# Weight and bias centering moved from the Vector engine to Scalar and GpSimd, with parameter loads moved to the Scalar queue

A Trainium2 kernel in raw Bass, reviewed for correctness before it was run.

## The reference

~~~python
import numpy as np
import jax
import jax.numpy as jnp
def _softmax(x, axis=-1):
    return jax.nn.softmax(x, axis=axis)
def _gelu(x):
    return jax.nn.gelu(x, approximate=True)
def _silu(x):
    return jax.nn.silu(x)
def _sigmoid(x):
    return jax.nn.sigmoid(x)
def _layernorm(x, axis=-1, eps=1e-05):
    m = jnp.mean(x, axis=axis, keepdims=True)
    v = jnp.var(x, axis=axis, keepdims=True)
    return (x - m) / jnp.sqrt(v + eps)
def _scatter_add(tgt, idx, src, axis=0):
    return tgt.at[idx].add(src)
def _segment_sum(src, seg, n):
    return jax.ops.segment_sum(src, seg, n)
kernel_name = 'mk_sandwich_d1_jaxref_r8_b83e02'
def setup_inputs(seed: int=0):
    np.random.seed(seed)
    _w = jnp.asarray
    def _L0_attn_setup():
        import jax, jax.numpy as jnp
        import numpy as np
        DIM = 128
        HEADS = 1
        HDIM = DIM // HEADS
        INNER = 16
        B, L = (2, 512)
        ROPE_BASE = 32.0
        def _apply_rope(x, pos, base):
            d = x.shape[-1]
            inv_freq = base ** (-jnp.arange(0, d, 2, dtype=jnp.float32) / d)
            ang = pos[:, None].astype(jnp.float32) * inv_freq
            emb = jnp.concatenate([ang, ang], axis=-1)
            cos = jnp.cos(emb)[None, :, None, :].astype(x.dtype)
            sin = jnp.sin(emb)[None, :, None, :].astype(x.dtype)
            x1, x2 = (x[..., :d // 2], x[..., d // 2:])
            rot = jnp.concatenate([-x2, x1], axis=-1)
            return x * cos + rot * sin
        key = jax.random.key(seed)
        ks = jax.random.split(key, 7)
        hidden_states = jax.random.normal(ks[0], (B, L, DIM), dtype=jnp.float32)
        Wq = jax.random.normal(ks[1], (DIM, DIM), dtype=jnp.float32) * 0.02
        Wk = jax.random.normal(ks[2], (DIM, DIM), dtype=jnp.float32) * 0.02
        fc1_w = jax.random.normal(ks[3], (INNER, 1), dtype=jnp.float32) * 0.1
        fc1_b = jax.random.normal(ks[4], (INNER,), dtype=jnp.float32) * 0.1
        fc2_w = jax.random.normal(ks[5], (DIM, INNER), dtype=jnp.float32) * 0.1
        fc2_b = jax.random.normal(ks[6], (DIM,), dtype=jnp.float32) * 0.1
        return {'hidden_states': hidden_states, 'Wq': Wq, 'Wk': Wk, 'fc1_w': fc1_w, 'fc1_b': fc1_b, 'fc2_w': fc2_w, 'fc2_b': fc2_b}
    _L0_attn_in = _L0_attn_setup()
    def _L0_ffn_setup():
        import jax, jax.numpy as jnp
        import numpy as np
        B, S, D, O, H, E, K = (4, 128, 128, 128, 256, 16, 4)
        key = jax.random.key(seed)
        ks = jax.random.split(key, 8)
        x = jax.random.normal(ks[0], (B, S, D), dtype=jnp.float32)
        w_gate = jax.random.normal(ks[1], (D, E), dtype=jnp.float32) * 0.01
        w_noise = jnp.zeros((D, E), dtype=jnp.float32)
        W1 = jax.random.normal(ks[2], (E, D, H), dtype=jnp.float32) * (1.0 / np.sqrt(D))
        b1 = jnp.zeros((E, H), dtype=jnp.float32)
        W2 = jax.random.normal(ks[3], (E, H, O), dtype=jnp.float32) * (1.0 / np.sqrt(H))
        b2 = jnp.zeros((E, O), dtype=jnp.float32)
        return {'x': x, 'w_gate': w_gate, 'w_noise': w_noise, 'W1': W1, 'b1': b1, 'W2': W2, 'b2': b2}
    _L0_ffn_in = _L0_ffn_setup()
    _d = {'L0_attn_hidden_states': _L0_attn_in['hidden_states'], 'L0_attn_Wq': _L0_attn_in['Wq'], 'L0_attn_Wk': _L0_attn_in['Wk'], 'L0_attn_fc1_w': _L0_attn_in['fc1_w'], 'L0_attn_fc1_b': _L0_attn_in['fc1_b'], 'L0_attn_fc2_w': _L0_attn_in['fc2_w'], 'L0_attn_fc2_b': _L0_attn_in['fc2_b'], 'L0_ffn_w_gate': _L0_ffn_in['w_gate'], 'L0_ffn_w_noise': _L0_ffn_in['w_noise'], 'L0_ffn_W1': _L0_ffn_in['W1'], 'L0_ffn_b1': _L0_ffn_in['b1'], 'L0_ffn_W2': _L0_ffn_in['W2'], 'L0_ffn_b2': _L0_ffn_in['b2']}
    _x0 = _d['L0_attn_hidden_states']
    _d['L0_attn_hidden_states'] = jax.random.normal(jax.random.fold_in(jax.random.key(seed), 1), (2, 2048, 128), dtype=_x0.dtype)
    del _x0
    return _d
def reference(L0_attn_hidden_states, L0_attn_Wq, L0_attn_Wk, L0_attn_fc1_w, L0_attn_fc1_b, L0_attn_fc2_w, L0_attn_fc2_b, L0_ffn_w_gate, L0_ffn_w_noise, L0_ffn_W1, L0_ffn_b1, L0_ffn_W2, L0_ffn_b2):
    def _L0_attn_ref(hidden_states, Wq, Wk, fc1_w, fc1_b, fc2_w, fc2_b):
        import jax, jax.numpy as jnp
        import numpy as np
        DIM = 128
        HEADS = 1
        HDIM = DIM // HEADS
        INNER = 16
        B, L = (2, 512)
        ROPE_BASE = 32.0
        def _apply_rope(x, pos, base):
            d = x.shape[-1]
            inv_freq = base ** (-jnp.arange(0, d, 2, dtype=jnp.float32) / d)
            ang = pos[:, None].astype(jnp.float32) * inv_freq
            emb = jnp.concatenate([ang, ang], axis=-1)
            cos = jnp.cos(emb)[None, :, None, :].astype(x.dtype)
            sin = jnp.sin(emb)[None, :, None, :].astype(x.dtype)
            x1, x2 = (x[..., :d // 2], x[..., d // 2:])
            rot = jnp.concatenate([-x2, x1], axis=-1)
            return x * cos + rot * sin
        b, l, _ = hidden_states.shape
        q = (hidden_states @ Wq.T).reshape(b, l, HEADS, HDIM).astype(jnp.bfloat16)
        k = (hidden_states @ Wk.T).reshape(b, l, HEADS, HDIM).astype(jnp.bfloat16)
        pos = jnp.arange(l)
        q = _apply_rope(q, pos, ROPE_BASE)
        k = _apply_rope(k, pos, ROPE_BASE)
        scores = jnp.einsum('bqhd,bkhd->bhqk', q.astype(jnp.float32), k.astype(jnp.float32)) / HDIM ** 0.5
        causal = jnp.tril(jnp.ones((l, l), dtype=bool))
        exp_qk = jnp.where(causal[None, None], jnp.exp(scores), 0.0)
        o = jnp.swapaxes(exp_qk.sum(axis=-1), 1, 2)
        o = jax.nn.relu(o @ fc1_w.T + fc1_b)
        return o @ fc2_w.T + fc2_b
    def _L0_ffn_ref(x, w_gate, w_noise, W1, b1, W2, b2):
        import jax, jax.numpy as jnp
        import numpy as np
        B, S, D, O, H, E, K = (4, 128, 128, 128, 256, 16, 4)
        logits = jnp.zeros((x.shape[0], x.shape[1], E), dtype=x.dtype).at[..., 1].set(100.0)
        top_vals, top_idx = jax.lax.top_k(logits, K)
        gates_k = jax.nn.softmax(top_vals, axis=-1)
        gates = jnp.einsum('bske,bsk->bse', jax.nn.one_hot(top_idx, E, dtype=x.dtype), gates_k)
        h = jax.nn.relu(jnp.einsum('bsd,edh->ebsh', x, W1) + b1[:, None, None, :])
        y = jnp.einsum('ebsh,eho->ebso', h, W2) + b2[:, None, None, :]
        out = jnp.einsum('ebso,bse->bso', y, gates)
        return out
    x = L0_attn_hidden_states
    x = x + _layernorm(_L0_attn_ref(_layernorm(x, axis=-1), L0_attn_Wq, L0_attn_Wk, L0_attn_fc1_w, L0_attn_fc1_b, L0_attn_fc2_w, L0_attn_fc2_b), axis=-1)
    x = x + _layernorm(_L0_ffn_ref(_layernorm(x, axis=-1), L0_ffn_w_gate, L0_ffn_w_noise, L0_ffn_W1, L0_ffn_b1, L0_ffn_W2, L0_ffn_b2), axis=-1)
    return x
_drawn_inputs = setup_inputs
def setup_inputs(seed=0):
    import zlib
    import numpy as np
    out = dict(_drawn_inputs(seed))
    spreads = {'L0_ffn_w_noise': (0.0, 0.1), 'L0_ffn_b1': (0.0, 0.1), 'L0_ffn_b2': (0.0, 0.1)}
    factors = {}
    for name, (base, spread) in spreads.items():
        noise = np.random.default_rng([zlib.crc32(name.encode()), seed]).standard_normal(out[name].shape)
        drawn = base * np.exp(spread * noise) if base else spread * noise
        out[name] = jnp.asarray(drawn.astype(out[name].dtype))
    for name, factor in factors.items():
        out[name] = (out[name] * factor).astype(out[name].dtype)
    return out
~~~

## The kernel before

This version passed the check below.

~~~python
import concourse.bass as bass
from concourse import mybir
from contextlib import ExitStack
F32 = mybir.dt.float32
BF16 = mybir.dt.bfloat16
ALU = mybir.AluOpType
ACT = mybir.ActivationFunctionType
AX = mybir.AxisListType
P = 128
TILES = 4
GROUP = TILES * P
HALF = P // 2
INNER = 16
BLOCK = 32
HIDDEN = 256
HC = HIDDEN // P
EXPERT = 1
EPS = 1e-5
MASKED = -1e30
SEGMENT = 1024
PER_SEG = SEGMENT // GROUP
class Signal:
    def __init__(self, ctx, nc, name, owner):
        self.owner = owner
        self.sems = {}
        self.make = lambda who: ctx.enter_context(nc.semaphore(f"{name}_{who}"))
    def sem(self, who):
        if who not in self.sems:
            self.sems[who] = self.make(who)
        return self.sems[who]
    def done(self, instruction, n):
        instruction.then_inc(self.sem(self.owner(n)), 1)
    def wait(self, engine, n):
        who = self.owner(n)
        engine.wait_ge(self.sem(who), sum(self.owner(m) == who for m in range(n + 1)))
class Chain:
    def __init__(self, engine, sem):
        self.engine, self.sem, self.n = engine, sem, 0
    def link(self, instruction):
        self.n += 1
        instruction.then_inc(self.sem, 1)
        self.engine.wait_ge(self.sem, self.n)
def segments(gb):
    return -(-(gb + 1) // PER_SEG)
GROUP_ORDER = [0, 1, 4, 5, 2, 6, 3, 7]
FRONT_CUT = {0: [2, 2]}
BACK_CUT = {7: [2, 2]}
FRONT_START = [-0.0501, 1.3311, 2.8173, 6.977, 8.3002, 11.8574, 16.3204, 22.9598, 29.3254]
FRONT_STRETCH = [0.9674, 0.9919, 1.1235, 0.8768, 0.8728, 1.0482, 1.0206, 0.9695, 1.0]
FRONT_AT = {"stat1": 0.0, "rs1": 1.8998, "norm1": 2.6356, "norm1b": 2.745, "tr1": 5.2119, "+tr1": 5.2628,
            "q": 6.068, "+q": 6.4192, "k": 6.9826, "+k": 7.4968, "swap": 10.303, "cos": 9.1731, "rope": 12.0307}
MIDDLE_START = [10.4177, 15.213, 20.1807, 25.6794, 30.6768, 36.7086, 42.8594, 49.3608, 52.9793]
MIDDLE_LASTS = [2.2872, 3.2904, 2.0, 4.4351, 5.908, 4.2631, 5.7392, 3.5926, 5.4644]
EXP_LAG = 0.3861
BACK_START = [15.003, 20.4605, 25.2532, 31.8693, 36.9232, 41.5804, 49.2414, 53.58, 57.7583]
BACK_STRETCH = [1.0086, 0.994, 1.0328, 0.9648, 0.9918, 1.0083, 0.9815, 1.0997, 0.9882]
BACK_AFTER = {"sum": 0.0585, "hT": 1.8025, "+hT": 1.8228, "fc2": 2.8994, "stat3": 3.1456, "rs3": 4.5266,
              "x1": 5.4964, "stat4": 6.1013, "rs4": 6.9293, "norm4": 8.2568, "norm4b": 8.3669, "trz": 10.5165,
              "+trz": 10.8025, "h0": 12.5937, "+h0": 12.8176, "h1": 13.8046, "+h1": 14.0617, "y": 16.868,
              "stat5": 17.5337, "rs5": 18.6609, "out": 20.8786}
DOES = {"cos": "PDPPPPDDD", "tr1": "DAAAAAAAD", "q": "ADAAAAAAD", "k": "AAAAAAAAA", "hT": "AAAAAAAAA",
        "stat3": "AAAAADAAA", "trz": "AAAADDDDD", "h0": "AADDDAADA", "h1": "AAAADAAAA", "stat5": "DDDAAAAAA",
        "norm1": "DDPDPPPDD", "norm1b": "PPPPPPDDD", "norm4": "PPDPPPPDD", "norm4b": "DDPPDDPDD"}
def cut(groups, cuts):
    units = []
    for g in groups:
        j = 0
        for n in cuts.get(g, [TILES]):
            units.append((g, j, n))
            j += n
    return units
def plan(per_batch):
    fronts = cut(GROUP_ORDER, FRONT_CUT)
    backs = cut(GROUP_ORDER, BACK_CUT)
    steps = []
    def at(t, name, *args):
        steps.append((t, len(steps), (name, *args)))
    for n, t in enumerate(FRONT_START):
        for name, after in FRONT_AT.items():
            at(t + after * FRONT_STRETCH[n], name, n)
    for m, (g, j0, tiles) in enumerate(backs):
        parts = [(j, s) for j in range(j0, j0 + tiles) for s in range(segments(g % per_batch))]
        for i, (j, s) in enumerate(parts):
            t = MIDDLE_START[m] + MIDDLE_LASTS[m] * i / len(parts)
            at(t, "scores", m, g, j, s)
            at(t + EXP_LAG, "exp", m, g, j, s)
        for name, after in BACK_AFTER.items():
            at(BACK_START[m] + after * BACK_STRETCH[m], name, m)
    order = [step for _, _, step in sorted(steps)]
    for name in {step[0] for step in order}:
        assert [s for s in order if s[0] == name] == [s for _, _, s in steps if s[0] == name], name
    return fronts, backs, order
def build(nc, x, tables, wqk_t, fc1_wb, fc2_wb, w1, b1, w2, b2, out):
    batch, length, dim = x.shape
    n_groups = batch * length // GROUP
    per_batch = length // GROUP
    fronts, backs, ORDER = plan(per_batch)
    engine_of = {"A": "act", "D": "dve", "P": "pool"}
    own = {name: (lambda n, who=who: engine_of[who[n]]) for name, who in DOES.items()}
    SCALE = 1.0 / float(dim) ** 0.5
    x_v = x.rearrange("b (g j p) d -> (b g) p j d", j=TILES, p=P)
    out_v = out.rearrange("b (g j p) d -> (b g) p j d", j=TILES, p=P)
    with ExitStack() as ctx:
        def sb(name, shape, dt):
            return ctx.enter_context(nc.sbuf_tensor(name, shape, dt))
        def sem(name):
            return ctx.enter_context(nc.semaphore(name))
        def signal(name, owner):
            return Signal(ctx, nc, name, owner if callable(owner) else lambda n: owner)
        ident = sb("ident", [P, P], F32)
        ident_b = sb("ident_b", [P, P], BF16)
        later = sb("later", [P, P], BF16)
        ones_b = sb("ones_b", [P, P], BF16)
        half_neg = sb("half_neg", [P, TILES], F32)
        table = sb("table", [P, 2, length], BF16)
        wqk = sb("wqk", [P, 2, P], F32)
        fc1 = sb("fc1", [P, 2], F32)
        fc2 = sb("fc2", [P, TILES, P], F32)
        w1_s = sb("w1_s", [P, HIDDEN], F32)
        b1_s = sb("b1_s", [P, HC], F32)
        w2_s = sb("w2_s", [P, HC, P], F32)
        b2_f = sb("b2_f", [P, P], F32)
        b2_r = sb("b2_r", [P, 2, P], F32)
        b2_h = sb("b2_h", [P, 3, P], BF16)
        b2_s = sb("b2_s", [P, TILES, P], BF16)
        means = sb("means", [P, 4], F32)
        x_s = sb("x_s", [P, n_groups, TILES, P], F32)
        xn = sb("xn", [P, 2, TILES, P], F32)
        xT = sb("xT", [P, 2, GROUP], F32)
        qk = sb("qk", [P, n_groups, 2, GROUP], BF16)
        qk_swap = sb("qk_swap", [P, n_groups, 2, GROUP], BF16)
        rot = sb("rot", [P, 2, 2, 2, GROUP], BF16)
        qk_r = sb("qk_r", [P, n_groups, 2, GROUP], BF16)
        rows = sb("rows", [P, n_groups, 2, TILES], F32)
        osum = sb("osum", [P, 2, TILES, BLOCK], F32)
        h1T = sb("h1T", [P, 2, P], F32)
        x1 = sb("x1", [P, n_groups, TILES, P], F32)
        z = sb("z", [P, 2, TILES, P], F32)
        zT = sb("zT", [P, 2, GROUP], F32)
        hid = sb("hid", [P, 2, HC, GROUP], F32)
        out_s = sb("out_s", [P, n_groups, TILES, P], F32)
        junk = sb("junk", [P, len(backs), 2, TILES, P], BF16)
        stats = sb("stats", [P, n_groups, 4, TILES, 6], F32)
        mv = sb("mv", [P, n_groups, 4, TILES, 2], F32)
        neg_mean = sb("neg_mean", [P, n_groups, TILES], F32)
        ve = sb("ve", [P, n_groups, 4, TILES], F32)
        rstd = sb("rstd", [P, n_groups, 4, TILES], F32)
        score = [ctx.enter_context(nc.psum_tensor(f"score{i}", [P, SEGMENT], F32)) for i in range(2)]
        ring = [ctx.enter_context(nc.psum_tensor(f"ring{i}", [P, GROUP], F32)) for i in range(2)]
        net = [ctx.enter_context(nc.psum_tensor(f"net{i}", [P, TILES, P], F32)) for i in range(2)]
        s_x = [sem(f"s_x{n}") for n in range(len(fronts))]
        s_table = [sem(f"s_table{c}") for c in range(per_batch)]
        s_swap = [sem(f"s_swap{n}") for n in range(len(fronts))]
        s_wqk, s_fc1, s_fc2, s_w1, s_w2, s_b2 = (sem("s_" + n) for n in ["wqk", "fc1", "fc2", "w1", "w2", "b2"])
        s_out = sem("s_out")
        s_zeroed, s_const, s_fc2c, s_b2c = (sem("s_" + n) for n in ["zeroed", "const", "fc2c", "b2c"])
        s_dve, s_pool = sem("s_dve"), sem("s_pool")
        made = {n: signal("made_" + n, "pe") for n in ["tr1", "q", "k", "scores", "hT", "fc2", "trz", "h0", "h1", "y"]}
        taken = {n: signal("taken_" + n, own[n]) for n in ["tr1", "q", "k", "hT", "trz", "h0", "h1"]}
        takes = {"+" + n: n for n in taken}
        var = {1: signal("var1", "dve"), 3: signal("var3", own["stat3"]),
               4: signal("var4", "dve"), 5: signal("var5", own["stat5"])}
        ready_r = {n: signal(f"rstd{n}", "pool") for n in [1, 3, 4, 5]}
        normed = {n: signal(n + "_done", own[n]) for n in ["norm1", "norm1b", "norm4", "norm4b"]}
        s_cos = signal("cos", own["cos"])
        s_rope = signal("roped", "dve")
        s_exp = signal("exps", "act")
        s_sums = signal("sums", "dve")
        s_x1 = signal("x1d", "dve")
        s_fin = signal("fin", "dve")
        slot = {1: 0, 3: 1, 4: 2, 5: 3}
        ring_users = [(st[0], st[1]) for st in ORDER if st[0] in taken]
        net_users = [(st[0], st[1]) for st in ORDER if st[0] in ("fc2", "y")]
        segs = [st[1:] for st in ORDER if st[0] == "scores"]
        seg_no = {st: i for i, st in enumerate(segs)}
        last_seg = [max(i for i, st in enumerate(segs) if st[0] == m) for m in range(len(backs))]
        front_of = {(g, j): n for n, (g, j0, tiles) in enumerate(fronts) for j in range(j0, j0 + tiles)}
        def ring_of(name, n):
            return ring[ring_users.index((name, n)) % 2]
        def net_of(name, n):
            return net[net_users.index((name, n)) % 2]
        block = ctx.enter_context(nc.Block())
        def load_x(eng, n):
            g, j0, tiles = fronts[n]
            eng.dma_start(x_s[:, g, j0:j0 + tiles], x_v[g][:, j0:j0 + tiles]).then_inc(s_x[n], 16)
        def load_table(eng, c):
            eng.dma_start(table[:, :, c * GROUP:(c + 1) * GROUP],
                          tables[:, :, c * GROUP:(c + 1) * GROUP]).then_inc(s_table[c], 16)
        @block.sync
        def _(eng):
            load_x(eng, 0)
            load_x(eng, 1)
            eng.dma_start(wqk[:, :, :], wqk_t).then_inc(s_wqk, 16)
            load_x(eng, 2)
            load_table(eng, 0)
            load_x(eng, 3)
            load_table(eng, 1)
            load_x(eng, 4)
            eng.wait_ge(s_zeroed, 2)
            for j in range(TILES):
                eng.dma_start(fc2[BLOCK * j:BLOCK * j + INNER + 1, j, :], fc2_wb).then_inc(s_fc2, 16)
                eng.dma_start(fc1[BLOCK * j:BLOCK * j + INNER + 1, :], fc1_wb).then_inc(s_fc1, 16)
            eng.dma_start(w1_s[:, :], w1[EXPERT]).then_inc(s_w1, 16)
            eng.dma_start(b1_s[:, :], b1[EXPERT]).then_inc(s_w1, 16)
            eng.dma_start(w2_s[:, :, :], w2[EXPERT].rearrange("(c p) o -> p c o", p=P)).then_inc(s_w2, 16)
            for part in range(3):
                eng.dma_start(b2_f[32 * part:32 * part + 1, :], b2[EXPERT:EXPERT + 1, :]).then_inc(s_b2, 16)
            late = [lambda: load_x(eng, 5), lambda: load_table(eng, 2), lambda: load_x(eng, 6),
                    lambda: load_table(eng, 3), *[lambda n=n: load_x(eng, n) for n in range(7, len(fronts))]]
            for name, n, *rest in ORDER:
                if name == "swap":
                    g, j0, tiles = fronts[n]
                    c = slice(j0 * P, (j0 + tiles) * P)
                    taken["q"].wait(eng, n)
                    taken["k"].wait(eng, n)
                    eng.dma_start(qk_swap[0:HALF, g, :, c], qk[HALF:P, g, :, c]).then_inc(s_swap[n], 16)
                    eng.dma_start(qk_swap[HALF:P, g, :, c], qk[0:HALF, g, :, c]).then_inc(s_swap[n], 16)
                    for load in late[3 * n:3 * n + 3]:
                        load()
                if name == "out":
                    g, j0, tiles = backs[n]
                    s_fin.wait(eng, n)
                    eng.dma_start(out_v[g][:, j0:j0 + tiles], out_s[:, g, j0:j0 + tiles]).then_inc(s_out, 16)
            eng.wait_ge(s_out, 16 * len(backs))
        def rope_part(n):
            g, j0, tiles = fronts[n]
            return g, slice(j0 * P, (j0 + tiles) * P), tiles * P, (g % per_batch) * GROUP + j0 * P
        def cos_product(eng, n):
            g, c, w, t0 = rope_part(n)
            eng.wait_ge(s_table[g % per_batch], 16)
            taken["q"].wait(eng, n)
            taken["k"].wait(eng, n)
            if n >= 2:
                s_rope.wait(eng, n - 2)
            if own["cos"](n) == "pool":
                for t in range(2):
                    last = eng.tensor_tensor(rot[:, n % 2, 0, t, 0:w], qk[:, g, t, c], table[:, 0, t0:t0 + w],
                                             ALU.mult)
            else:
                cos = table[:, 0, t0:t0 + w].unsqueeze(1).to_broadcast([P, 2, w])
                last = eng.tensor_tensor(rot[:, n % 2, 0, :, 0:w], qk[:, g, :, c], cos, ALU.mult)
            s_cos.done(last, n)
        def norm(eng, name, m):
            k = int(name[4])
            g, j0, tiles = fronts[m] if k == 1 else backs[m]
            src, dst, reader = (x_s, xn, "tr1") if k == 1 else (x1, z, "trz")
            if m >= 2:
                made[reader].wait(eng, m - 2)
            ready_r[k].wait(eng, m)
            for j in range(tiles // 2, tiles) if name[-1] == "b" else range(tiles // 2):
                last = eng.tensor_scalar(dst[:, m % 2, j, :], src[:, g, j0 + j, :],
                                         neg_mean[:, g, j0 + j:j0 + j + 1],
                                         rstd[:, g, slot[k], j0 + j:j0 + j + 1], ALU.add, ALU.mult)
            normed[name].done(last, m)
        @block.gpsimd
        def _(eng):
            own_chain = Chain(eng, s_pool)
            eng.memset(half_neg[:, :], -0.5)
            eng.memset(ident[:, :], 0.0)
            eng.memset(ident_b[:, :], 0.0)
            own_chain.link(eng.memset(later[:, :], 0.0))
            eng.affine_select(out=ident[:, :], in_=ident[:, :], compare_op=ALU.not_equal, fill=1.0, base=0,
                              pattern=[[-1, P]], channel_multiplier=1)
            eng.affine_select(out=ident_b[:, :], in_=ident_b[:, :], compare_op=ALU.not_equal, fill=1.0, base=0,
                              pattern=[[-1, P]], channel_multiplier=1)
            eng.affine_select(out=later[:, :], in_=later[:, :], compare_op=ALU.is_ge, fill=MASKED, base=0,
                              pattern=[[-1, P]], channel_multiplier=1).then_inc(s_const, 1)
            for name, m, *rest in ORDER:
                if name in ("rs1", "rs3", "rs4", "rs5"):
                    k = int(name[2])
                    g, j0, tiles = fronts[m] if k == 1 else backs[m]
                    t = slice(j0, j0 + tiles)
                    var[k].wait(eng, m)
                    own_chain.link(eng.tensor_scalar(ve[:, g, slot[k], t], mv[:, g, slot[k], t, 1], EPS, None, ALU.add))
                    ready_r[k].done(eng.tensor_tensor(rstd[:, g, slot[k], t], ve[:, g, slot[k], t],
                                                      half_neg[:, 0:tiles], ALU.pow), m)
                elif name in normed and own[name](m) == "pool":
                    norm(eng, name, m)
                elif name == "cos" and own["cos"](m) == "pool":
                    cos_product(eng, m)
        def take(eng, who, name, m):
            src = ring_of(name, m)
            on_act = who == "act"
            g, j0, tiles = fronts[m] if name in ("tr1", "q", "k") else backs[m]
            w = tiles * P
            def copy(dst, src):
                return eng.activation(dst, src, ACT.Copy) if on_act else eng.tensor_copy(dst, src)
            made[name].wait(eng, m)
            if name in ("tr1", "trz"):
                if m >= 2:
                    made["k" if name == "tr1" else "h1"].wait(eng, m - 2)
                ins = copy((xT if name == "tr1" else zT)[:, m % 2, 0:w], src[:, 0:w])
            elif name in ("q", "k"):
                ins = copy(qk[:, g, 0 if name == "q" else 1, j0 * P:j0 * P + w], src[:, 0:w])
            elif name == "hT":
                if m >= 2:
                    made["fc2"].wait(eng, m - 2)
                if m == 0:
                    eng.wait_ge(s_fc1, 16 * TILES)
                r = tiles * BLOCK
                ins = eng.activation(h1T[0:r, m % 2, :], src[0:r, 0:P], ACT.Relu, scale=fc1[0:r, 0:1],
                                     bias=fc1[0:r, 1:2])
            else:
                c = int(name[1])
                if m == 0:
                    eng.wait_ge(s_w1, 32)
                if m >= 2:
                    made["y"].wait(eng, m - 2)
                dst = hid[:, m % 2, c, 0:w]
                if on_act:
                    ins = eng.activation(dst, src[:, 0:w], ACT.Relu, bias=b1_s[:, c:c + 1])
                else:
                    ins = eng.tensor_scalar(dst, src[:, 0:w], b1_s[:, c:c + 1], 0.0, ALU.add, ALU.max)
            taken[name].done(ins, m)
        @block.scalar
        def _(eng):
            for name, m, *rest in ORDER:
                if name == "exp":
                    g, j, s = rest
                    i = seg_no[(m, g, j, s)]
                    width = min((g % per_batch) * GROUP + (j + 1) * P - s * SEGMENT, SEGMENT)
                    made["scores"].wait(eng, i)
                    s_exp.done(eng.activation(score[i % 2][:, 0:width], score[i % 2][:, 0:width], ACT.Exp, scale=SCALE,
                                              accum_out=rows[:, g, s, j:j + 1]), i)
                elif name in takes and own[takes[name]](m) == "act":
                    take(eng, "act", takes[name], m)
                elif name in ("stat3", "stat5") and own[name](m) == "act":
                    k = int(name[4])
                    made["fc2" if k == 3 else "y"].wait(eng, m)
                    src = net_of("fc2" if k == 3 else "y", m)
                    g, j0, tiles = backs[m]
                    for j in range(tiles):
                        last = eng.activation(junk[:, m, k // 4, j, :], src[:, j, :], ACT.Square, scale=SCALE,
                                              accum_out=mv[:, g, slot[k], j0 + j, 1:2])
                    var[k].done(last, m)
        @block.vector
        def _(eng):
            own_chain = Chain(eng, s_dve)
            eng.memset(b2_f[:, :], 0.0).then_inc(s_zeroed, 1)
            eng.memset(fc1[:, :], 0.0)
            eng.memset(fc2[:, :, :], 0.0).then_inc(s_zeroed, 1)
            def bn(k, m, src):
                g, j0, tiles = fronts[m] if k == 1 else backs[m]
                for j in range(tiles):
                    last = eng.bn_stats(stats[:, g, slot[k], j0 + j, :], src(j))
                own_chain.link(last)
                for j in range(j0, j0 + tiles):
                    last = eng.bn_aggr(mv[:, g, slot[k], j, :], stats[:, g, slot[k], j, :])
                if k == 1:
                    own_chain.link(last)
                    last = eng.tensor_scalar(neg_mean[:, g, j0:j0 + tiles],
                                             mv[:, g, slot[k], j0:j0 + tiles, 0], -1.0, None, ALU.mult)
                var[k].done(last, m)
            def setup_small():
                eng.memset(ones_b[:, :], 1.0)
                eng.memset(b2_s[:, :, :], 0.0)
                eng.wait_ge(s_fc2, 16 * TILES)
                own_chain.link(eng.reduce_sum(means[:, 0:1], fc2[:, :, :], AX.XY))
                own_chain.link(eng.tensor_scalar(means[:, 1:2], means[:, 0:1], 1.0 / P, None, ALU.mult))
                for j in range(TILES):
                    r = slice(BLOCK * j, BLOCK * (j + 1))
                    last = eng.tensor_scalar(fc2[r, j, :], fc2[r, j, :], means[r, 1:2], None, ALU.subtract)
                last.then_inc(s_fc2c, 1)
            def setup_ffn():
                eng.wait_ge(s_w2, 16)
                own_chain.link(eng.reduce_sum(means[:, 2:4], w2_s[:, :, :], AX.X))
                own_chain.link(eng.tensor_scalar(means[:, 0:2], means[:, 2:4], 1.0 / P, None, ALU.mult))
                for c in range(HC):
                    last = eng.tensor_scalar(w2_s[:, c, :], w2_s[:, c, :], means[:, c:c + 1], None, ALU.subtract)
                own_chain.link(last)
                eng.wait_ge(s_b2, 48)
                own_chain.link(eng.reduce_sum(means[:, 2:3], b2_f[:, :], AX.X))
                own_chain.link(eng.tensor_scalar(means[:, 3:4], means[:, 2:3], 1.0 / P, None, ALU.mult))
                own_chain.link(eng.tensor_scalar(b2_f[:, :], b2_f[:, :], means[:, 3:4], None, ALU.subtract))
                own_chain.link(eng.tensor_copy(b2_h[:, 0, :], b2_f[:, :]))
                own_chain.link(eng.tensor_tensor(b2_r[:, 0, :], b2_f[:, :], b2_h[:, 0, :], ALU.subtract))
                own_chain.link(eng.tensor_copy(b2_h[:, 1, :], b2_r[:, 0, :]))
                own_chain.link(eng.tensor_tensor(b2_r[:, 1, :], b2_r[:, 0, :], b2_h[:, 1, :], ALU.subtract))
                own_chain.link(eng.tensor_copy(b2_h[:, 2, :], b2_r[:, 1, :]))
                for part in range(3):
                    r = slice(32 * part, 32 * part + 1)
                    last = eng.tensor_copy(b2_s[r, :, :], b2_h[r, part:part + 1, :].to_broadcast([1, TILES, P]))
                last.then_inc(s_b2c, 1)
            def rope(n):
                g, c, w, t0 = rope_part(n)
                s_cos.wait(eng, n)
                eng.wait_ge(s_swap[n], 32)
                sin = table[:, 1, t0:t0 + w].unsqueeze(1).to_broadcast([P, 2, w])
                own_chain.link(eng.tensor_tensor(rot[:, n % 2, 1, :, 0:w], qk_swap[:, g, :, c], sin, ALU.mult))
                s_rope.done(eng.tensor_tensor(qk_r[:, g, :, c], rot[:, n % 2, 0, :, 0:w], rot[:, n % 2, 1, :, 0:w],
                                              ALU.add), n)
            def row_sums(m):
                g, j0, tiles = backs[m]
                s_exp.wait(eng, last_seg[m])
                if m >= 2:
                    made["hT"].wait(eng, m - 2)
                dst = osum[:, m % 2, 0:tiles, :]
                parts = [rows[:, g, s, j0:j0 + tiles].unsqueeze(2).to_broadcast([P, tiles, BLOCK]) for s in range(2)]
                if segments(g % per_batch) == 2:
                    s_sums.done(eng.tensor_tensor(dst, parts[0], parts[1], ALU.add), m)
                else:
                    s_sums.done(eng.tensor_copy(dst, parts[0]), m)
            def add_net(k, m, dst, prev):
                g, j0, tiles = backs[m]
                bank = net_of("fc2" if k == 3 else "y", m)
                ready_r[k].wait(eng, m)
                for j in range(tiles):
                    last = eng.scalar_tensor_tensor(dst[:, g, j0 + j, :], bank[:, j, :],
                                                    rstd[:, g, slot[k], j0 + j:j0 + j + 1], prev[:, g, j0 + j, :],
                                                    ALU.mult, ALU.add)
                return last
            for name, m, *rest in ORDER:
                if name == "stat1":
                    g, j0, _ = fronts[m]
                    eng.wait_ge(s_x[m], 16)
                    bn(1, m, lambda j: x_s[:, g, j0 + j, :])
                elif name == "rope":
                    rope(m)
                    if m == 1:
                        setup_small()
                    if m == 2:
                        setup_ffn()
                elif name == "sum":
                    row_sums(m)
                elif name in ("stat3", "stat5") and own[name](m) == "dve":
                    net_name = "fc2" if name == "stat3" else "y"
                    made[net_name].wait(eng, m)
                    bn(int(name[4]), m, lambda j: net_of(net_name, m)[:, j, :])
                elif name == "x1":
                    s_x1.done(add_net(3, m, x1, x_s), m)
                elif name == "stat4":
                    g, j0, _ = backs[m]
                    s_x1.wait(eng, m)
                    bn(4, m, lambda j: x1[:, g, j0 + j, :])
                elif name == "out":
                    s_fin.done(add_net(5, m, out_s, x1), m)
                elif name in normed and own[name](m) == "dve":
                    norm(eng, name, m)
                elif name == "cos" and own["cos"](m) == "dve":
                    cos_product(eng, m)
                elif name in takes and own[takes[name]](m) == "dve":
                    take(eng, "dve", takes[name], m)
        @block.tensor
        def _(eng):
            eng.wait_ge(s_const, 1)
            def free_ring(name, m):
                k = ring_users.index((name, m))
                if k >= 2:
                    taken[ring_users[k - 2][0]].wait(eng, ring_users[k - 2][1])
            def free_net(name, m):
                k = net_users.index((name, m))
                if k >= 2:
                    who, n = net_users[k - 2]
                    (s_x1 if who == "fc2" else s_fin).wait(eng, n)
            for name, m, *rest in ORDER:
                if name in taken:
                    free_ring(name, m)
                    bank = ring_of(name, m)
                if name != "scores":
                    g, j0, tiles = (fronts if name in FRONT_AT else backs)[m]
                    w = tiles * P
                if name == "tr1" or name == "trz":
                    for half in ("norm1", "norm1b") if name == "tr1" else ("norm4", "norm4b"):
                        normed[half].wait(eng, m)
                    src = xn if name == "tr1" else z
                    for j in range(tiles):
                        mm = eng.transpose(bank[:, j * P:(j + 1) * P], src[:, m % 2, j, :], ident[:, :])
                    made[name].done(mm, m)
                elif name in ("q", "k"):
                    taken["tr1"].wait(eng, m)
                    if m == 0 and name == "q":
                        eng.wait_ge(s_wqk, 16)
                    made[name].done(eng.matmul(bank[:, 0:w], wqk[:, 0 if name == "q" else 1, :], xT[:, m % 2, 0:w],
                                               start=True, stop=True), m)
                elif name == "scores":
                    g, j, s = rest
                    i = seg_no[(m, g, j, s)]
                    gb, g0 = g % per_batch, g - g % per_batch
                    if i >= 2:
                        s_exp.wait(eng, i - 2)
                    if s == 0:
                        s_rope.wait(eng, front_of[g, j])
                    query = qk_r[:, g, 0, j * P:(j + 1) * P]
                    for c in range(s * PER_SEG, min(gb + 1, (s + 1) * PER_SEG)):
                        width = GROUP if c < gb else (j + 1) * P
                        at = (c - s * PER_SEG) * GROUP
                        mm = eng.matmul(score[i % 2][:, at:at + width], query, qk_r[:, g0 + c, 1, 0:width],
                                        start=True, stop=c < gb)
                    if c == gb:
                        mm = eng.matmul(score[i % 2][:, at + width - P:at + width], ident_b[:, :], later[:, :],
                                        start=False, stop=True)
                    made["scores"].done(mm, i)
                elif name == "hT":
                    s_sums.wait(eng, m)
                    o = osum[:, m % 2, 0:tiles, :].rearrange("p j c -> p (j c)")
                    made[name].done(eng.transpose(bank[0:tiles * BLOCK, 0:P], o, ident[:, :]), m)
                elif name == "fc2":
                    taken["hT"].wait(eng, m)
                    if m == 0:
                        eng.wait_ge(s_fc2c, 1)
                    free_net(name, m)
                    made[name].done(eng.matmul(net_of(name, m)[:, 0:tiles, :], h1T[0:tiles * BLOCK, m % 2, :],
                                               fc2[0:tiles * BLOCK, 0:tiles, :],
                                               start=True, stop=True), m)
                elif name in ("h0", "h1"):
                    c = int(name[1])
                    taken["trz"].wait(eng, m)
                    if m == 0:
                        eng.wait_ge(s_w1, 32)
                    made[name].done(eng.matmul(bank[:, 0:w], w1_s[:, c * P:(c + 1) * P], zT[:, m % 2, 0:w],
                                               start=True, stop=True), m)
                elif name == "y":
                    taken["h0"].wait(eng, m)
                    taken["h1"].wait(eng, m)
                    if m == 0:
                        eng.wait_ge(s_b2c, 1)
                    free_net(name, m)
                    bank = net_of(name, m)
                    eng.matmul(bank[:, 0:tiles, :], ones_b[:, :], b2_s[:, 0:tiles, :], start=True, stop=False)
                    for j in range(tiles):
                        for c in range(HC):
                            mm = eng.matmul(bank[:, j, :], hid[:, m % 2, c, j * P:(j + 1) * P], w2_s[:, c, :],
                                            start=False, stop=(j == tiles - 1 and c == HC - 1))
                    made[name].done(mm, m)
def kernel(**inputs):
    import numpy as np
    import concourse.bacc as bacc
    from concourse.bass_utils import run_bass_kernel_spmd
    x = np.asarray(inputs["L0_attn_hidden_states"])
    _, length, dim = x.shape
    inv_freq = np.float32(32.0) ** (-np.arange(0, dim, 2, dtype=np.float32) / np.float32(dim))
    ang = np.arange(length, dtype=np.float32)[None, :] * inv_freq[:, None]
    cos, sin = np.cos(ang), np.sin(ang)
    tables = np.stack([np.concatenate([cos, cos]), np.concatenate([-sin, sin])], axis=1)
    arrays = {
        "x": x,
        "tables": tables.astype(np.dtype("bfloat16")),
        "wqk_t": np.stack([np.asarray(inputs["L0_attn_Wq"]).T, np.asarray(inputs["L0_attn_Wk"]).T], axis=1),
        "fc1_wb": np.concatenate([np.stack([np.asarray(inputs["L0_attn_fc1_w"]).reshape(-1),
                                            np.asarray(inputs["L0_attn_fc1_b"])], axis=1),
                                  np.array([[0.0, 1.0]], np.float32)]),
        "fc2_wb": np.concatenate([np.asarray(inputs["L0_attn_fc2_w"]).T,
                                  np.asarray(inputs["L0_attn_fc2_b"]).reshape(1, -1)]),
        "w1": np.asarray(inputs["L0_ffn_W1"]),
        "b1": np.ascontiguousarray(np.asarray(inputs["L0_ffn_b1"]).reshape(-1, HC, P).transpose(0, 2, 1)),
        "w2": np.asarray(inputs["L0_ffn_W2"]),
        "b2": np.asarray(inputs["L0_ffn_b2"]),
    }
    nc = bacc.Bacc("TRN2", target_bir_lowering=False, num_devices=1)
    aps = {n: nc.dram_tensor(n, a.shape, mybir.dt.from_np(a.dtype), kind="ExternalInput").ap()
           for n, a in arrays.items()}
    out = nc.dram_tensor("out", x.shape, F32, kind="ExternalOutput").ap()
    build(nc, **aps, out=out)
    r = run_bass_kernel_spmd(nc, [arrays], core_ids=[0])
    return r.results[0]["out"]
~~~

## The change

The one-time preparation of `fc2`, `w2` and `b2` (subtracting row means, and splitting `b2` into three bf16 parts) is taken off the busy Vector engine. Scalar now forms each negative mean with `ACT.Copy` and `accum_out`, and adds it back through an `Identity` bias into the fresh buffers `fc2_c` and `w2_c`, and into `b2_r`. GpSimd computes the residuals of `b2`, leaving Vector three one-row casts. The parameter loads move from the sync queue to the Scalar queue, and `b2_s` shrinks to one copy that the matmul broadcasts over the tiles.

~~~diff
--- before.py
+++ after.py
@@ -119,11 +119,14 @@
         w1_s = sb("w1_s", [P, HIDDEN], F32)
         b1_s = sb("b1_s", [P, HC], F32)
         w2_s = sb("w2_s", [P, HC, P], F32)
         b2_f = sb("b2_f", [P, P], F32)
-        b2_r = sb("b2_r", [P, 2, P], F32)
-        b2_h = sb("b2_h", [P, 3, P], BF16)
-        b2_s = sb("b2_s", [P, TILES, P], BF16)
+        b2_r = sb("b2_r", [P, 3, P], F32)
+        b2_h = sb("b2_h", [P, 2, P], BF16)
+        b2_s = sb("b2_s", [P, P], BF16)
+        spare = sb("spare", [P, TILES * P], F32)
+        w2_c = sb("w2_c", [P, HC, P], F32)
+        fc2_c = sb("fc2_c", [P, TILES, P], F32)
         means = sb("means", [P, 4], F32)
         x_s = sb("x_s", [P, n_groups, TILES, P], F32)
         xn = sb("xn", [P, 2, TILES, P], F32)
         xT = sb("xT", [P, 2, GROUP], F32)
@@ -153,8 +156,11 @@
         s_swap = [sem(f"s_swap{n}") for n in range(len(fronts))]
         s_wqk, s_fc1, s_fc2, s_w1, s_w2, s_b2 = (sem("s_" + n) for n in ["wqk", "fc1", "fc2", "w1", "w2", "b2"])
         s_out = sem("s_out")
         s_zeroed, s_const, s_fc2c, s_b2c = (sem("s_" + n) for n in ["zeroed", "const", "fc2c", "b2c"])
+        s_blank, s_ones, s_w2c, s_b2m = (sem("s_" + n) for n in ["blank", "ones", "w2c", "b2m"])
+        s_b2p, s_blank_b2 = sem("s_b2p"), sem("s_blank_b2")
+        s_mean_w2, s_mean_b2, s_mean_fc2 = (sem("s_mean_" + n) for n in ["w2", "b2", "fc2"])
         s_dve, s_pool = sem("s_dve"), sem("s_pool")
         made = {n: signal("made_" + n, "pe") for n in ["tr1", "q", "k", "scores", "hT", "fc2", "trz", "h0", "h1", "y"]}
         taken = {n: signal("taken_" + n, own[n]) for n in ["tr1", "q", "k", "hT", "trz", "h0", "h1"]}
         takes = {"+" + n: n for n in taken}
@@ -189,23 +195,13 @@
         @block.sync
         def _(eng):
             load_x(eng, 0)
             load_x(eng, 1)
-            eng.dma_start(wqk[:, :, :], wqk_t).then_inc(s_wqk, 16)
             load_x(eng, 2)
             load_table(eng, 0)
             load_x(eng, 3)
             load_table(eng, 1)
             load_x(eng, 4)
-            eng.wait_ge(s_zeroed, 2)
-            for j in range(TILES):
-                eng.dma_start(fc2[BLOCK * j:BLOCK * j + INNER + 1, j, :], fc2_wb).then_inc(s_fc2, 16)
-                eng.dma_start(fc1[BLOCK * j:BLOCK * j + INNER + 1, :], fc1_wb).then_inc(s_fc1, 16)
-            eng.dma_start(w1_s[:, :], w1[EXPERT]).then_inc(s_w1, 16)
-            eng.dma_start(b1_s[:, :], b1[EXPERT]).then_inc(s_w1, 16)
-            eng.dma_start(w2_s[:, :, :], w2[EXPERT].rearrange("(c p) o -> p c o", p=P)).then_inc(s_w2, 16)
-            for part in range(3):
-                eng.dma_start(b2_f[32 * part:32 * part + 1, :], b2[EXPERT:EXPERT + 1, :]).then_inc(s_b2, 16)
             late = [lambda: load_x(eng, 5), lambda: load_table(eng, 2), lambda: load_x(eng, 6),
                     lambda: load_table(eng, 3), *[lambda n=n: load_x(eng, n) for n in range(7, len(fronts))]]
             for name, n, *rest in ORDER:
                 if name == "swap":
@@ -255,8 +251,9 @@
         @block.gpsimd
         def _(eng):
             own_chain = Chain(eng, s_pool)
             eng.memset(half_neg[:, :], -0.5)
+            eng.memset(b2_s[:, :], 0.0).then_inc(s_blank_b2, 1)
             eng.memset(ident[:, :], 0.0)
             eng.memset(ident_b[:, :], 0.0)
             own_chain.link(eng.memset(later[:, :], 0.0))
             eng.affine_select(out=ident[:, :], in_=ident[:, :], compare_op=ALU.not_equal, fill=1.0, base=0,
@@ -264,9 +261,17 @@
             eng.affine_select(out=ident_b[:, :], in_=ident_b[:, :], compare_op=ALU.not_equal, fill=1.0, base=0,
                               pattern=[[-1, P]], channel_multiplier=1)
             eng.affine_select(out=later[:, :], in_=later[:, :], compare_op=ALU.is_ge, fill=MASKED, base=0,
                               pattern=[[-1, P]], channel_multiplier=1).then_inc(s_const, 1)
+            def split_b2():
+                eng.wait_ge(s_b2m, 1)
+                own_chain.link(eng.tensor_copy(b2_h[:, 0, :], b2_r[:, 0, :]))
+                own_chain.link(eng.tensor_tensor(b2_r[:, 1, :], b2_r[:, 0, :], b2_h[:, 0, :], ALU.subtract))
+                own_chain.link(eng.tensor_copy(b2_h[:, 1, :], b2_r[:, 1, :]))
+                eng.tensor_tensor(b2_r[:, 2, :], b2_r[:, 1, :], b2_h[:, 1, :], ALU.subtract).then_inc(s_b2p, 1)
             for name, m, *rest in ORDER:
+                if name == "rs1" and m == 6:
+                    split_b2()
                 if name in ("rs1", "rs3", "rs4", "rs5"):
                     k = int(name[2])
                     g, j0, tiles = fronts[m] if k == 1 else backs[m]
                     t = slice(j0, j0 + tiles)
@@ -313,9 +318,48 @@
                     ins = eng.tensor_scalar(dst, src[:, 0:w], b1_s[:, c:c + 1], 0.0, ALU.add, ALU.max)
             taken[name].done(ins, m)
         @block.scalar
         def _(eng):
+            eng.dma_start(wqk[:, :, :], wqk_t).then_inc(s_wqk, 16)
+            eng.dma_start(w2_s[:, :, :], w2[EXPERT].rearrange("(c p) o -> p c o", p=P)).then_inc(s_w2, 16)
+            eng.wait_ge(s_zeroed, 2)
+            for part in range(3):
+                eng.dma_start(b2_f[32 * part:32 * part + 1, :], b2[EXPERT:EXPERT + 1, :]).then_inc(s_b2, 16)
+            for j in range(TILES):
+                eng.dma_start(fc2[BLOCK * j:BLOCK * j + INNER + 1, j, :], fc2_wb).then_inc(s_fc2, 16)
+                eng.dma_start(fc1[BLOCK * j:BLOCK * j + INNER + 1, :], fc1_wb).then_inc(s_fc1, 16)
+            eng.dma_start(w1_s[:, :], w1[EXPERT]).then_inc(s_w1, 16)
+            eng.dma_start(b1_s[:, :], b1[EXPERT]).then_inc(s_w1, 16)
+            def center_w2():
+                eng.wait_ge(s_w2, 16)
+                for c in range(HC):
+                    eng.activation(spare[:, c * P:(c + 1) * P], w2_s[:, c, :], ACT.Copy, scale=-1.0 / P,
+                                   accum_out=means[:, c:c + 1]).then_inc(s_mean_w2, 1)
+                eng.wait_ge(s_mean_w2, HC)
+                for c in range(HC):
+                    eng.activation(w2_c[:, c, :], w2_s[:, c, :], ACT.Identity,
+                                   bias=means[:, c:c + 1]).then_inc(s_w2c, 1)
+            def center_b2():
+                eng.wait_ge(s_b2, 48)
+                eng.activation(spare[:, 0:P], b2_f[:, :], ACT.Copy, scale=-1.0 / P,
+                               accum_out=means[:, 3:4]).then_inc(s_mean_b2, 1)
+                eng.wait_ge(s_mean_b2, 1)
+                eng.activation(b2_r[:, 0, :], b2_f[:, :], ACT.Identity, bias=means[:, 3:4]).then_inc(s_b2m, 1)
+            def center_fc2():
+                eng.wait_ge(s_fc2, 16 * TILES)
+                eng.activation(spare[:, :], fc2[:, :, :].rearrange("p j o -> p (j o)"), ACT.Copy, scale=-1.0 / P,
+                               accum_out=means[:, 2:3]).then_inc(s_mean_fc2, 1)
+                eng.wait_ge(s_mean_fc2, 1)
+                for j in range(TILES):
+                    r = slice(BLOCK * j, BLOCK * (j + 1))
+                    eng.activation(fc2_c[r, j, :], fc2[r, j, :], ACT.Identity,
+                                   bias=means[r, 2:3]).then_inc(s_fc2c, 1)
             for name, m, *rest in ORDER:
+                if name == "k" and m == 2:
+                    center_w2()
+                    center_b2()
+                if name == "k" and m == 3:
+                    center_fc2()
                 if name == "exp":
                     g, j, s = rest
                     i = seg_no[(m, g, j, s)]
                     width = min((g % per_batch) * GROUP + (j + 1) * P - s * SEGMENT, SEGMENT)
@@ -338,8 +382,10 @@
             own_chain = Chain(eng, s_dve)
             eng.memset(b2_f[:, :], 0.0).then_inc(s_zeroed, 1)
             eng.memset(fc1[:, :], 0.0)
             eng.memset(fc2[:, :, :], 0.0).then_inc(s_zeroed, 1)
+            eng.memset(fc2_c[:, :, :], 0.0).then_inc(s_blank, 1)
+            eng.memset(ones_b[:, :], 1.0).then_inc(s_ones, 1)
             def bn(k, m, src):
                 g, j0, tiles = fronts[m] if k == 1 else backs[m]
                 for j in range(tiles):
                     last = eng.bn_stats(stats[:, g, slot[k], j0 + j, :], src(j))
@@ -350,38 +396,8 @@
                     own_chain.link(last)
                     last = eng.tensor_scalar(neg_mean[:, g, j0:j0 + tiles],
                                              mv[:, g, slot[k], j0:j0 + tiles, 0], -1.0, None, ALU.mult)
                 var[k].done(last, m)
-            def setup_small():
-                eng.memset(ones_b[:, :], 1.0)
-                eng.memset(b2_s[:, :, :], 0.0)
-                eng.wait_ge(s_fc2, 16 * TILES)
-                own_chain.link(eng.reduce_sum(means[:, 0:1], fc2[:, :, :], AX.XY))
-                own_chain.link(eng.tensor_scalar(means[:, 1:2], means[:, 0:1], 1.0 / P, None, ALU.mult))
-                for j in range(TILES):
-                    r = slice(BLOCK * j, BLOCK * (j + 1))
-                    last = eng.tensor_scalar(fc2[r, j, :], fc2[r, j, :], means[r, 1:2], None, ALU.subtract)
-                last.then_inc(s_fc2c, 1)
-            def setup_ffn():
-                eng.wait_ge(s_w2, 16)
-                own_chain.link(eng.reduce_sum(means[:, 2:4], w2_s[:, :, :], AX.X))
-                own_chain.link(eng.tensor_scalar(means[:, 0:2], means[:, 2:4], 1.0 / P, None, ALU.mult))
-                for c in range(HC):
-                    last = eng.tensor_scalar(w2_s[:, c, :], w2_s[:, c, :], means[:, c:c + 1], None, ALU.subtract)
-                own_chain.link(last)
-                eng.wait_ge(s_b2, 48)
-                own_chain.link(eng.reduce_sum(means[:, 2:3], b2_f[:, :], AX.X))
-                own_chain.link(eng.tensor_scalar(means[:, 3:4], means[:, 2:3], 1.0 / P, None, ALU.mult))
-                own_chain.link(eng.tensor_scalar(b2_f[:, :], b2_f[:, :], means[:, 3:4], None, ALU.subtract))
-                own_chain.link(eng.tensor_copy(b2_h[:, 0, :], b2_f[:, :]))
-                own_chain.link(eng.tensor_tensor(b2_r[:, 0, :], b2_f[:, :], b2_h[:, 0, :], ALU.subtract))
-                own_chain.link(eng.tensor_copy(b2_h[:, 1, :], b2_r[:, 0, :]))
-                own_chain.link(eng.tensor_tensor(b2_r[:, 1, :], b2_r[:, 0, :], b2_h[:, 1, :], ALU.subtract))
-                own_chain.link(eng.tensor_copy(b2_h[:, 2, :], b2_r[:, 1, :]))
-                for part in range(3):
-                    r = slice(32 * part, 32 * part + 1)
-                    last = eng.tensor_copy(b2_s[r, :, :], b2_h[r, part:part + 1, :].to_broadcast([1, TILES, P]))
-                last.then_inc(s_b2c, 1)
             def rope(n):
                 g, c, w, t0 = rope_part(n)
                 s_cos.wait(eng, n)
                 eng.wait_ge(s_swap[n], 32)
@@ -415,12 +431,15 @@
                     eng.wait_ge(s_x[m], 16)
                     bn(1, m, lambda j: x_s[:, g, j0 + j, :])
                 elif name == "rope":
                     rope(m)
-                    if m == 1:
-                        setup_small()
-                    if m == 2:
-                        setup_ffn()
+                    if m == 4:
+                        eng.wait_ge(s_blank_b2, 1)
+                        eng.wait_ge(s_b2p, 1)
+                        for part in range(3):
+                            r = slice(32 * part, 32 * part + 1)
+                            last = eng.tensor_copy(b2_s[r, :], b2_r[r, part, :])
+                        last.then_inc(s_b2c, 1)
                 elif name == "sum":
                     row_sums(m)
                 elif name in ("stat3", "stat5") and own[name](m) == "dve":
                     net_name = "fc2" if name == "stat3" else "y"
@@ -496,12 +515,13 @@
                     made[name].done(eng.transpose(bank[0:tiles * BLOCK, 0:P], o, ident[:, :]), m)
                 elif name == "fc2":
                     taken["hT"].wait(eng, m)
                     if m == 0:
-                        eng.wait_ge(s_fc2c, 1)
+                        eng.wait_ge(s_blank, 1)
+                        eng.wait_ge(s_fc2c, TILES)
                     free_net(name, m)
                     made[name].done(eng.matmul(net_of(name, m)[:, 0:tiles, :], h1T[0:tiles * BLOCK, m % 2, :],
-                                               fc2[0:tiles * BLOCK, 0:tiles, :],
+                                               fc2_c[0:tiles * BLOCK, 0:tiles, :],
                                                start=True, stop=True), m)
                 elif name in ("h0", "h1"):
                     c = int(name[1])
                     taken["trz"].wait(eng, m)
@@ -513,14 +533,17 @@
                     taken["h0"].wait(eng, m)
                     taken["h1"].wait(eng, m)
                     if m == 0:
                         eng.wait_ge(s_b2c, 1)
+                        eng.wait_ge(s_w2c, HC)
+                        eng.wait_ge(s_ones, 1)
                     free_net(name, m)
                     bank = net_of(name, m)
-                    eng.matmul(bank[:, 0:tiles, :], ones_b[:, :], b2_s[:, 0:tiles, :], start=True, stop=False)
+                    eng.matmul(bank[:, 0:tiles, :], ones_b[:, :], b2_s[:, :].unsqueeze(1).to_broadcast([P, tiles, P]),
+                               start=True, stop=False)
                     for j in range(tiles):
                         for c in range(HC):
-                            mm = eng.matmul(bank[:, j, :], hid[:, m % 2, c, j * P:(j + 1) * P], w2_s[:, c, :],
+                            mm = eng.matmul(bank[:, j, :], hid[:, m % 2, c, j * P:(j + 1) * P], w2_c[:, c, :],
                                             start=False, stop=(j == tiles - 1 and c == HC - 1))
                     made[name].done(mm, m)
 def kernel(**inputs):
     import numpy as np
~~~

## The check

The check is the build for the chip, then a run in the instruction-level simulator with its race detector on. The run must end, and the outputs must be finite and agree with the reference within bounds. The ways it can end:

A. it passes
B. a data race: two accesses to the same memory (SBUF, PSUM or DRAM) that nothing orders, a PSUM bank conflict among them
C. a semaphore race: a wait that different increments can meet, or an increment or clear that is not ordered with a wait and can change what the wait sees
D. deadlock or hang: instructions wait on each other for ever, whether the build finds the cycle, the simulator stops, or the run times out
E. NaN or inf turns up in an output or on the way
F. wrong values: finite, but they differ from the reference by more than the check allows
G. a read of memory that was never written or still holds another tile's data, or an access out of bounds
H. the build refuses the kernel: no space, an operand or instruction that the hardware rules do not allow, or a check of the builder such as low-precision accumulation
I. the chip stops the program with an error

## The review, before the run

**`fc2_c`, the least trusted place.** Vector clears it with `eng.memset(fc2_c[:, :, :], 0.0).then_inc(s_blank, 1)`, and Scalar then writes blocks of it in `center_fc2`. Scalar never waits on `s_blank`. Its only direct wait on Vector's setup is `s_zeroed >= 2`, which is met one instruction before that memset.

The order must therefore come indirectly. `center_fc2` runs at step `k` 3, at 6.977 + 6.9826·0.8768 = 13.10. Before that Scalar takes `tr1` 1 (`+tr1` at 6.55, owner A). That take waits for PE's transpose, and the transpose waited for `norm1` 1, which Vector runs after the memset. Engine completion is in order, and the passing version already relied on this: the `fc1` memset had no increment of its own before its DMA. The pair is ordered. PE waits for both `s_blank` and all `TILES` increments of `s_fc2c`.

**Deadlock over the new waits.** The program order of each engine follows `ORDER`.
- Scalar centers `w2` and `b2` at `k` 2, time 10.66, waiting only on DMAs and on itself.
- GpSimd runs `split_b2` at `rs1` 6, time 16.3204 + 1.9389 = 18.26.
- Vector waits for `s_b2p` after `rope` 4, time 8.3002 + 10.5004 = 18.80.
- PE needs `s_fc2c` at 17.93 and `s_b2c` at about 32.0.

All new edges point backward in time. Some old waits do not: `cos` 4 on GpSimd at 16.31 waits for `rope` 2 at 16.33, and `scores` of unit 0 waits for `rope` 1. Before `rs1` 6, GpSimd needs nothing from Vector later than `rope` 2 and `stat1` 5. Both precede `rope` 4 on Vector, so no cycle closes.

**`spare`.** Three routines on Scalar overwrite it. `eng.wait_ge(s_mean_w2, HC)` stands before the reuse in `center_b2`, and `eng.wait_ge(s_mean_b2, 1)` before the reuse in `center_fc2`. Both are safe.

**`means`.** Columns 0 and 1 serve `w2`, 2 serves `fc2` and 3 serves `b2`. Each is written once, and a Scalar self-wait precedes its use as a bias.

**`b2_r`, `b2_h`, `b2_s`.**
- Part 0 of `b2_r` is written by Scalar, and GpSimd waits on `s_b2m`.
- Each dependent GpSimd step is linked, and the last one raises `s_b2p`.
- Vector's read of part 0 is ordered through GpSimd.
- The `b2_s` memset on GpSimd is ordered before Vector's writes by `s_blank_b2`.
- PE waits on `s_b2c`.

All 128 rows of `b2_s` are initialised, and rows 0, 32 and 64 hold the three parts.

**Counts.** `s_fc2` and `s_fc1` receive 4×16 against 64. `s_b2` gets 48 against 48, `s_w1` 32 against 32, `s_w2c` 2 against `HC`, and `s_fc2c` 4 against `TILES`. Each semaphore has one kind of producer. About 91 semaphores are used.

**Loads.** The DMAs into `fc1`, `fc2` and `b2_f` follow Scalar's `eng.wait_ge(s_zeroed, 2)`. The loads of `wqk` and `w2_s` need no earlier clear.

**Removed Vector links.** `rot` reuse is still ordered by the next `rope`'s own link and by `s_rope`. The `bn` and norm chains keep their own waits.

**Space.** SBUF is about 180 kB per partition, below the roughly 208 KiB that the Trainium skill's SBUF page gives as usable.

**Operands.** The broadcast moving operand is `[P, tiles, P]` with a zero step, at most 512 columns. It matches `bank[:, 0:tiles, :]`. Partition slices start at 0, 32, 64 or 96. The mixed fp32/bf16 subtract on GpSimd and the scaled `Copy` with `accum_out` are new forms, with a small risk of refusal.

**Numerics.** The accumulated `-x/P` is the negative row mean. `fc2` rows are zero outside their own tile, so the sum over 512 columns is the row sum over 128. Casting `b2_r` parts 0, 1 and 2 gives the same three-term split as before. The `Square`-based variances still see centered rows.

Chances: A 88%, B 4%, C 1%, D 2%, E 0.5%, F 1.5%, G 0.5%, H 2%, I 0.5%.
Forecast: A.

## The result

The version passed the check.

## An earlier try

An earlier version of this change failed with a data race:

~~~text
RaceCondition: Serialization hazard (Pool instruction with Q7 core 0 reading SBUF partitions 32-47 then Pool instruction with Q7 core 2 reading SBUF partitions 32-47): the earlier instruction is Pool instruction #55 and engine Pool is only synchronized with Pool instructions through #53 when the current instruction issues; two Q7 cores both reading, or both writing, the same 16 SBUF partitions at the same time can corrupt data and hang the Pool engine (seen on trn2 hardware). Make the Pool engine wait for the earlier instruction's completion before it issues the current one.
Earlier instruction:
I-226 :  PL TensorCopy out=[dt.bfloat16@b2_s_set+4096:[[128, 1], [1, 128]]] in=[dt.float32@b2_r_set+12416:[[384, 1], [1, 128]]] 
Current instruction:
I-229 :  PL TensorScalarPtr wait:S[var1_dve]>=7 out=[dt.float32@ve_set+96:[[128, 128], [1, 4]]] in=[dt.float32@mv_set+193:[[256, 128], [2, 4]], 0.00001] op0=AluOpType.add reverse0=False op1=AluOpType.bypass reverse1=False apply_transpose=False is_tensor_scalar_addr=False is_scalar_tensor_tensor=False is_tensor_tensor_scan=False negate_second_output=False  update:S[s_pool]++1
~~~

From that version to this one:

~~~diff
--- before.py
+++ after.py
@@ -158,6 +158,7 @@
         s_out = sem("s_out")
         s_zeroed, s_const, s_fc2c, s_b2c = (sem("s_" + n) for n in ["zeroed", "const", "fc2c", "b2c"])
         s_blank, s_ones, s_w2c, s_b2m = (sem("s_" + n) for n in ["blank", "ones", "w2c", "b2m"])
+        s_b2p, s_blank_b2 = sem("s_b2p"), sem("s_blank_b2")
         s_mean_w2, s_mean_b2, s_mean_fc2 = (sem("s_mean_" + n) for n in ["w2", "b2", "fc2"])
         s_dve, s_pool = sem("s_dve"), sem("s_pool")
         made = {n: signal("made_" + n, "pe") for n in ["tr1", "q", "k", "scores", "hT", "fc2", "trz", "h0", "h1", "y"]}
@@ -251,7 +252,7 @@
         def _(eng):
             own_chain = Chain(eng, s_pool)
             eng.memset(half_neg[:, :], -0.5)
-            eng.memset(b2_s[:, :], 0.0)
+            eng.memset(b2_s[:, :], 0.0).then_inc(s_blank_b2, 1)
             eng.memset(ident[:, :], 0.0)
             eng.memset(ident_b[:, :], 0.0)
             own_chain.link(eng.memset(later[:, :], 0.0))
@@ -266,11 +267,7 @@
                 own_chain.link(eng.tensor_copy(b2_h[:, 0, :], b2_r[:, 0, :]))
                 own_chain.link(eng.tensor_tensor(b2_r[:, 1, :], b2_r[:, 0, :], b2_h[:, 0, :], ALU.subtract))
                 own_chain.link(eng.tensor_copy(b2_h[:, 1, :], b2_r[:, 1, :]))
-                own_chain.link(eng.tensor_tensor(b2_r[:, 2, :], b2_r[:, 1, :], b2_h[:, 1, :], ALU.subtract))
-                for part in range(3):
-                    r = slice(32 * part, 32 * part + 1)
-                    last = eng.tensor_copy(b2_s[r, :], b2_r[r, part, :])
-                last.then_inc(s_b2c, 1)
+                eng.tensor_tensor(b2_r[:, 2, :], b2_r[:, 1, :], b2_h[:, 1, :], ALU.subtract).then_inc(s_b2p, 1)
             for name, m, *rest in ORDER:
                 if name == "rs1" and m == 6:
                     split_b2()
@@ -435,6 +432,13 @@
                     bn(1, m, lambda j: x_s[:, g, j0 + j, :])
                 elif name == "rope":
                     rope(m)
+                    if m == 4:
+                        eng.wait_ge(s_blank_b2, 1)
+                        eng.wait_ge(s_b2p, 1)
+                        for part in range(3):
+                            r = slice(32 * part, 32 * part + 1)
+                            last = eng.tensor_copy(b2_s[r, :], b2_r[r, part, :])
+                        last.then_inc(s_b2c, 1)
                 elif name == "sum":
                     row_sums(m)
                 elif name in ("stat3", "stat5") and own[name](m) == "dve":
~~~

## Which parts matter

Each of these was run through the same check:

- the change without its part at lines 193 to 207 (from `eng.dma_start(wqk[:, :, :], wqk_t).then_inc(s_wqk, 16)`) of the kernel before: failed with a data race ("RaceCondition: Single-core race (core 0) / WRITE(wqk) without proper synchronization with prior op WRITE(wqk) that updates s_wqk to 16, but this WRITE only waited on s_wqk >= 0. Both are SDMA packets (numbered per (queue, engine) ring, over the whole run, in the order their producers registered them): prior is packets on HWDGE queue of Activation (qActDynamicHW) engines 0,1,2,3,4,5,6,7,8,9,10,11,12,13,14,15 (#0 on engine 0); current is packets on HWDGE queue of SP (qSPDynamicHW) engines 0,1,2,3,4,5,6,7,8,9,10,11,12,13,14,15 (#2 on engine 0): different DM")
- the change without its part at lines 317 to 342 (from `for name, m, *rest in ORDER:`) of the kernel before: deadlocked ("DeadlockException: Deadlock detected! / simulate(): machine quiescent with 22 timeline(s) still parked — deadlock: /   core 0 I-1182: parked on DeviceAcquire { device: Engine { engine: PE, component: WAIT_STAGE }, role: OTHER, parts: DeviceParts { mask: 65535, mode: 0 } }")
- the change without its part at lines 354 to 422 (from `def setup_small():`) of the kernel before: was refused by the build ("IndexError: too many indices for AP: access pattern is 2-dimensional, but 3 were indexed /   line 603, in kernel: build(nc, **aps, out=out) /   line 380, in build: @block.vector")

## Why

The only earlier fault shown was on GpSimd, and it explains the final layout. In the earlier version, GpSimd itself copied the three `b2` parts into rows 0, 32 and 64 of `b2_s`, and only the last copy had an increment, for PE.

The tool's offsets identify the pair:
- `b2_s_set+4096` is row 32 of a 128-wide tensor. `b2_r_set+12416` is 32·384 + 128, part 1 of row 32. So I-226 is the copy for `part` 1.
- I-229 waits for `var1_dve` at 7 and writes `ve_set+96`, which is 6·16: group 6, slot 0. It is the first add of `rs1` 6, which follows `split_b2()`.

Q7 core 0 served the one-row copy at partition 32, while core 2 reads partitions 32-47 for the full-height add. Pool was synchronized only through #53, and the copy is #55. The Trainium skill's GPSIMD page gives the general ground: consecutive Pool instructions are not a barrier between the cores. Its stated case is a stale read; the hazard of two cores reading the same partitions comes from the tool message.

The passing version keeps only full-height instructions in `split_b2`. Its last step raises `s_b2p` without a Pool wait, and the `rs1` add that follows also covers all 128 partitions. The three row copies now run on Vector behind `eng.wait_ge(s_b2p, 1)`. `eng.wait_ge(s_blank_b2, 1)` orders them after the GpSimd memset of `b2_s`, and PE waits on `s_b2c`. Linking all three copies on Pool might also have satisfied the detector; not run.

**`fc2_c`.** Vector clears it, Scalar fills the blocks, and Scalar has no wait on `s_blank`. The order is indirect. `center_fc2` runs at `k` 3, after Scalar has taken `tr1` 1. That take waits for PE's transpose, which waits for Vector's `norm1` 1, issued after the memset. Calling `center_fc2` before Scalar's first take would lose this path and let the memset race the fill; not run.

**Scratch on Scalar.** `spare` is written by three routines, so it is overwritten twice. `eng.wait_ge(s_mean_w2, HC)` and `eng.wait_ge(s_mean_b2, 1)` stand before the rewrites. The same kind of self-wait precedes each use of `means` as a bias.

**Loads.** The moved loads have one issuer each.
- With the old sync loads kept, the run failed: `wqk` was written from both the Activation and SP queues, and the second write had waited only on `s_wqk >= 0`.
- Without lines 317 to 342, which by the diff's line numbers cover the Scalar additions and Vector's two new memsets, the run deadlocked. In code order, PE's `q` 0 holds `eng.wait_ge(s_wqk, 16)`, and no engine is left to issue that load. So PE waits for an increment that does not exist. The message names PE's wait stage but not the semaphore, so this link is read from the code.
- With lines 354 to 422 left as they were, the build refused a three-index access, since `b2_s` is now two-dimensional. `setup_small` holds such an access in `b2_s[:, :, :]`.

**Numbers.** `Copy` with `scale=-1.0 / P` accumulates the negative mean, and the `Identity` bias adds it. An `fc2` row is zero outside its own 128 columns, so the 512-column sum is its row sum.

**Not settled.** The three left-out runs show that the pieces belong together. They do not show whether each new wait is needed. No run shows the rounding of the `b2` split on its own: GpSimd casts to form the residuals and Vector makes the final casts. On that point the pass shows only that the outputs are finite and stay within bounds.

## On a chip

The pass leaves open whether Vector's memset of `fc2_c` has landed on silicon before Scalar's fill, since that rests on an indirect path through the code and on Vector finishing its instructions in order. The Trainium skill's VectorE page reports stale reads between two consecutive Vector instructions with no semaphore, and that one intervening Vector instruction removed them. Here many instructions and several semaphores lie between, and nothing shown measures that case.

## The review in hindsight

The forecast was right. Two steps decided it. The review traced `fc2_c` to its real ordering path after noting "Scalar never waits on `s_blank`." It also placed the main new waits on the step timeline, took in two old waits that point forward, and found no cycle.

There is one real gap. On GpSimd the review wrote "Each dependent GpSimd step is linked, and the last one raises `s_b2p`" and stopped there. It did not ask whether that last, unlinked instruction is safe beside the next Pool instruction, when the eight cores are not ordered against each other. This was the boundary at which the earlier try failed.

The code closes the question. `eng.tensor_tensor(b2_r[:, 2, :], b2_r[:, 1, :], b2_h[:, 1, :], ALU.subtract)` and the `rs1` add both span all 128 partitions, so neither has a partition offset like that of the earlier one-row copy. The review's GpSimd doubt went instead to mixed-dtype operands, which the build accepted.

## What to carry to other kernels

When work moves to GpSimd, list each instruction's start partition and height beside those of the next Pool instructions. A short slice at partition 32 was served by core 0, and without a Pool wait it raced a full-height read by core 2. An increment that another engine waits on does not hold back Pool itself. When a load moves to another queue, check that exactly one issuer remains: two raced here, and with none the run deadlocked.
